# A change to a kernel

A Trainium2 kernel in raw Bass. Each change is traced through the code before it is run; then its result is given, and at the end why.

## The inputs

From the reference program:

~~~python
kernel_name = 'mk_decoder_preln_d1_seqx_r4_41ae4d'
~~~

The reference program's inputs, by name, type and shape:

~~~text
x: float32 [8, 512, 256]
ctx_1024: float32 [8, 64, 256]
mask_SxS2_ik1: int32 [512, 64]
L0_attn_w_q: float32 [16, 64, 256]
L0_attn_w_k: float32 [16, 64, 256]
L0_attn_w_v: float32 [16, 64, 256]
L0_attn_w_o: float32 [1024, 256]
L0_xattn_Wq: float32 [256, 256]
L0_xattn_bq: float32 [256]
L0_xattn_Wk: float32 [256, 256]
L0_xattn_bk: float32 [256]
L0_xattn_Wv: float32 [256, 256]
L0_xattn_bv: float32 [256]
L0_ffn_w1_w: float32 [1024, 256]
L0_ffn_w1_s: float32 [1024]
L0_ffn_w2_w: float32 [1024, 256]
L0_ffn_w2_s: float32 [1024]
L0_ffn_h1_w: float32 [1024, 1024]
L0_ffn_h1_s: float32 [1024]
L0_ffn_h2_w: float32 [1024, 1024]
L0_ffn_h2_s: float32 [1024]
L0_ffn_w3_w: float32 [256, 1024]
L0_ffn_w3_s: float32 [256]
~~~

## The kernel

This version passes the check below. Parts that the changes do not touch are left out, as marked.

~~~python
import concourse.bass as bass
from concourse import mybir
from contextlib import ExitStack
class Chan:
    def __init__(self, sem, step=1):
        self.sem, self.step, self.n = sem, step, 0
class Queues:
    def __init__(self):
        self.q = {k: [] for k in ("tensor", "vector", "scalar", "gpsimd", "sync")}
        self.seen = {k: {} for k in self.q}
    def wait(self, eng, events):
        for ev in events:
            if ev is None:
                continue
            ch, n = ev
            if self.seen[eng].get(ch, 0) < n:
                self.seen[eng][ch] = n
                self.q[eng].append(lambda e, ch=ch, n=n: e.wait_ge(ch.sem, n))
    def put(self, eng, fn, waits=(), sig=None):
        self.wait(eng, waits)
        if sig is None:
            self.q[eng].append(fn)
            return None
        sig.n += sig.step
        self.q[eng].append(lambda e: fn(e).then_inc(sig.sem, sig.step))
        return (sig, sig.n)
class Ring:
    def __init__(self, tiles):
        self.tiles, self.free, self.i = tiles, [[] for _ in tiles], -1
    def ready(self):
        return self.free[(self.i + 1) % len(self.tiles)] is not None
    def take(self):
        self.i += 1
        k = self.i % len(self.tiles)
        f, self.free[k] = self.free[k], None
        assert f is not None
        return k, self.tiles[k], f
B, T, C, H = 8, 512, 256, 16
NT = 4
S2 = 64
NEG = -1e30
DX, DN, DL, LAG = 2, 1, 1, 2
# ... lines 43 to 48 stand in the diff
    put = Q.put
    root = ExitStack()
    x1_d = nc.dram_tensor("x1_scratch", (B, T, C), f32, kind="Internal").ap()
    x2_d = nc.dram_tensor("x2_scratch", (B, T, C), f32, kind="Internal").ap()
    h_d = nc.dram_tensor("h_scratch", (B, 8, 128, T), f32, kind="Internal").ap()
    sems = {}
    def chan(name, step=1):
        if name not in sems:
            sems[name] = Chan(root.enter_context(nc.semaphore(name)), step)
        return sems[name]
    def dma(dst, src, name, waits=()):
        return put("sync", lambda e: e.dma_start(dst, src), waits, chan(name, 16))
    psum = [root.enter_context(nc.psum_tensor(f"bank{i}", [128, 512], f32)) for i in range(8)]
    def sbf(cx, name, shape, dt=f32):
        return cx.enter_context(nc.sbuf_tensor(name, shape, dt))
    ident = sbf(root, "ident", [128, 128])
    identr = sbf(root, "identr", [128, 128], f32r)
    s_c = chan("s_const")
    e0 = put("gpsimd", lambda e: e.memset(ident[:, :], 0.0), (), s_c)
    e_id = put("gpsimd", lambda e: e.affine_select(out=ident[:, :], in_=ident[:, :], compare_op=ALU.not_equal,
               fill=1.0, base=0, pattern=[[-1, 128]], channel_multiplier=1), [e0], s_c)
    e_idr = put("scalar", lambda e: e.activation(identr[:, :], ident[:, :], ACT.Copy), [e_id], chan("s_identr"))
    def copy(eng, dst, src, waits, sig, scale=1.0):
        if eng == "scalar":
            return put(eng, lambda e: e.activation(dst, src, ACT.Copy, scale=scale), waits, sig)
        return put(eng, lambda e: e.tensor_scalar(dst, src, scale, 1.0, ALU.mult, ALU.mult), waits, sig)
# ... lines 75 to 81 stand in the diff
            k, st, free = ring.take()
            e_ld = dma(st[:, 0:m], src[:, a:a + m], f"s_wld{k}", list(free) + list(waits))
            if scale != 1.0:
                e_ld = put("gpsimd", lambda e, st=st, m=m: e.tensor_scalar(
                    st[:, 0:m], st[:, 0:m], scale, 1.0, ALU.mult, ALU.mult), [e_ld], chan("s_wscale"))
            e_hi = copy(eng[0], dst_hi[:, a:a + m], st[:, 0:m], [e_ld] + list(waits), chan("s_whi_" + eng[0]))
            e_lo = minus(eng[1], dst_lo[:, a:a + m], st[:, 0:m], dst_hi[:, a:a + m], [e_hi],
# ... lines 89 to 95 stand in the diff
        return put("tensor", lambda e: e.matmul(dst, wlo, xhi, start=False, stop=last), (), sig)
    def layernorm(tag, x, xn, small, waits, free):
        st = small[:, :, 0:6]
        mv = small[:, :, 6:8]
        rs = small[:, :, 8:9]
        s = chan("s_ln")
        for t in range(NT):
            ev = put("vector", lambda e, t=t: e.bn_stats(st[:, t, :], x[:, t, :]), list(waits) + list(free), s)
        for t in range(NT):
            ev = put("vector", lambda e, t=t: e.bn_aggr(mv[:, t, :], st[:, t, :]), [ev], s)
        ev = put("vector", lambda e: e.tensor_scalar(rs, mv[:, :, 1:2], EPS, None, ALU.add), [ev], s)
        ev = put("gpsimd", lambda e: e.tensor_tensor(rs, rs, half[:, :].rearrange("p (t o) -> p t o", o=1), ALU.pow),
                 [ev, e_half], chan("s_rstd"))
        for t in range(NT):
            ev2 = put("vector", lambda e, t=t: e.tensor_scalar(xn[:, t, :], x[:, t, :], mv[:, t, 0:1], rs[:, t, :],
                      ALU.subtract, ALU.mult), [ev], s)
        return ev2
    def transpose_split(xn, e_xn, XT, free, ring, j, later=None, then=None):
        k, bank, bf = ring.take()
        for t in range(NT):
            ev = put("tensor", lambda e, t=t: e.transpose(bank[:, t * 128:t * 128 + 128],
                     xn[:, t, j * 128:j * 128 + 128], ident[:, :]), [e_xn, e_id] + list(bf),
                     chan("s_xnT") if t == NT - 1 else None)
        e_hi = copy("scalar", XT[:, 0, j, :], bank[:, :], [ev] + list(free), chan("s_xhi"))
        def rest():
            e_lo = minus("vector", XT[:, 1, j, :], bank[:, :], XT[:, 0, j, :], [e_hi] + list(free), chan("s_xlo"))
            ring.free[k] = [e_lo]
            if then:
                then(e_lo)
            return e_lo
        return later(1, rest) if later else rest()
    half = sbf(root, "half", [128, NT])
    e_half = put("gpsimd", lambda e: e.memset(half[:, :], -0.5), (), s_c)
    cx = ExitStack()
    cmask = sbf(cx, "cmask", [128, 128])
    cmaskr = sbf(cx, "cmaskr", [128, 128], f32r)
    e0 = put("gpsimd", lambda e: e.memset(cmask[:, :], 0.0), (), s_c)
    e0 = put("gpsimd", lambda e: e.affine_select(out=cmask[:, :], in_=cmask[:, :], compare_op=ALU.is_ge, fill=NEG,
             base=0, pattern=[[-1, 128]], channel_multiplier=1), [e0], s_c)
    e_cm = put("scalar", lambda e: e.activation(cmaskr[:, :], cmask[:, :], ACT.Copy), [e0], chan("s_identr"))
# ... lines 136 to 139 left out
    XTb = [sbf(cx, f"XT{i}", [128, 2, 2, 512], f32r) for i in range(2)]
    Kb = Ring([sbf(cx, f"K{i}", [128, 2, 512], f32r) for i in range(2)])
    Qb = Ring([sbf(cx, f"Qz{i}", [128, 2, 2, 512], f32r) for i in range(2)])
    Vb = Ring([sbf(cx, f"V{i}", [128, NT, 4, 256], f32r) for i in range(2)])
    Pb = Ring([sbf(cx, f"P{i}", [128, 1280]) for i in range(2)])
    PTb = Ring([sbf(cx, f"PT{i}", [128, 2, 1280], f32r) for i in range(2)])
    Yb = Ring([sbf(cx, f"Y{i}", [128, 2, 512], f32r) for i in range(4)])
    Yf = Ring([sbf(cx, "Yf0", [128, 512])])
    tmpb = Ring([sbf(cx, "ytmp", [128, 512])])
    xb = [sbf(cx, f"x{i}", [128, NT, 256]) for i in range(2)]
    xn = sbf(cx, "xn", [128, NT, 256])
    small = sbf(cx, "lnsmall", [128, NT, 9])
    stats = [sbf(cx, f"stats{i}", [128, 12]) for i in range(4)]
    stage = Ring([Pb.tiles[0][:, 0:1024], Pb.tiles[1][:, 0:1024], xb[1][:, :, :].rearrange("p t c -> p (t c)")])
    x_in = A["x"].rearrange("b (t p) c -> b p t c", p=128)
    x1_v = x1_d.rearrange("b (t p) c -> b p t c", p=128)
    x2_v = x2_d.rearrange("b (t p) c -> b p t c", p=128)
    out_v = out.rearrange("b (t p) c -> b p t c", p=128)
    Sr = Ring([psum[i] for i in (0, 1, 2)])
    Tr = Ring([psum[i] for i in (3, 4)])
    Or = Ring([psum[5]])
    Gr = Ring([psum[i] for i in (6, 7)])
    e_x = {0: dma(xb[0][:, :, :], x_in[0], "s_xld0")}
    flat = lambda w, i: w[:, i, :, :].rearrange("p k f -> p (k f)")
    e_wq = split_weight(stage, flat(Wq, 0), flat(Wq, 1), A["wq"], 2048, scale=0.125)
    e_wk = split_weight(stage, flat(Wk, 0), flat(Wk, 1), A["wk"], 2048)
    e_wv = split_weight(stage, flat(Wv, 0), flat(Wv, 1), A["wv"], 2048)
    e_wo = split_weight(stage, flat(Wo, 0), flat(Wo, 1), A["wo"], 2048)
    for i in range(2):
        Pb.free[i] = list(stage.free[i])
    e_x1free = list(stage.free[2])
    for i, q in enumerate(Qb.tiles):
        for a, (lo_p, hi_p) in enumerate(((64, 128), (0, 64))):
# ... lines 173 to 177 left out
    def defer(n, fn):
        due.append((slot[0] + n, fn))
# ... lines 180 to 183 left out
        for _, fn in now:
# ... lines 185 to 190 left out
        for _ in range(n):
# ... lines 192 to 200 left out
    e_XT, XT_free, e_xacc = {}, [[], []], {}
# ... lines 202 to 217 left out
    e_xn, e_st1 = {}, {}
    def proj(P, which):
        b, p = P // 8, P % 8
        def go():
            X = XTb[b % 2]
            until(lambda: len(e_XT.get(b, ())) == 2 and Gr.ready())
            W, ew = (Wq, e_wq) if which == "q" else (Wk, e_wk)
            k, bank, bf = Gr.take()
            fs = slice(p * 128, p * 128 + 128)
            for c in range(2):
                ev = mm3(bank[:, :], W[:, 0, c, fs], W[:, 1, c, fs], X[:, 0, c, :], X[:, 1, c, :],
                         c == 0, c == 1, list(bf) + e_XT[b] + ew, chan("s_qk") if c == 1 else None)
            if which == "k":
                kb, Kt, kf = Kb.take()
                e1 = copy("scalar", Kt[:, 0, :], bank[:, :], [ev] + list(kf), chan("s_qkhi"))
                def rest():
                    e2 = minus("vector", Kt[:, 1, :], bank[:, :], Kt[:, 0, :], [e1], chan("s_qklo"))
                    pairK[P] = (kb, Kt, e2)
                    Gr.free[k] = [e2]
            else:
                qb, Qt, qf = Qb.take()
                for a in range(2):
                    r = slice(64 * a, 64 * a + 64)
                    e1 = copy("scalar", Qt[r, a, 0, :], bank[r, :], [ev, e_qz] + list(qf), chan("s_qkhi"))
                def rest():
                    for a in range(2):
                        r = slice(64 * a, 64 * a + 64)
                        e2 = minus("vector", Qt[r, a, 1, :], bank[r, :], Qt[r, a, 0, :], [e1, e_qz] + list(qf),
                                   chan("s_qklo"))
                    pairQ[P] = (qb, Qt, e2)
                    Gr.free[k] = [e2]
            defer(1, rest)
            if P % 8 == 7 and which == "q":
                XT_free[b % 2] = [ev]
        return ((which, P), go)
    def vproj(Hf, t):
        b, hh = Hf // 2, Hf % 2
        def go():
            until(lambda: len(e_XT.get(b, ())) == 2 and Gr.ready() and Vb.ready() | (t > 0))
            if t == 0:
                halfV[Hf] = [*Vb.take(), None]
            kb, Vt, vf, _ = halfV[Hf]
            X = XTb[b % 2]
            k, bank, bf = Gr.take()
            ts = slice(t * 128, t * 128 + 128)
            fs = slice(hh * 512, hh * 512 + 512)
            for c in range(2):
                ev = mm3(bank[:, :], X[:, 0, c, ts], X[:, 1, c, ts], Wv[:, 0, c, fs], Wv[:, 1, c, fs],
                         c == 0, c == 1, list(bf) + e_XT[b] + e_wv, chan("s_v") if c == 1 else None)
            src = bank[:, :].rearrange("p (q a d) -> p q a d", q=4, a=2)
            v4 = Vt[:, t, :, :].rearrange("p q (s d) -> p q s d", d=64)
            e1 = copy("scalar", v4[:, :, 0:4:3, :], src, [ev] + list(vf), chan("s_vhi"))
            def rest():
                e2 = minus("vector", v4[:, :, 1:3, :], src, v4[:, :, 0:4:3, :], [e1] + list(vf), chan("s_vlo"))
                Gr.free[k] = [e2]
                halfV[Hf][3] = e2
            defer(1, rest)
        return (("v", Hf, t), go)
    Yslot = {}
    def oproj(Qr, tt):
        b = Qr // 4
        def go():
            until(lambda: 2 * Qr + 1 in Yslot and Gr.ready())
            k, bank, bf = Gr.take()
            for t in (2 * tt, 2 * tt + 1):
                o = bank[:, (t % 2) * 256:(t % 2) * 256 + 256]
                ts = slice(t * 128, t * 128 + 128)
                for i in range(2):
                    P = 2 * Qr + i
                    yk, Yt, ey = Yslot[P]
                    ev = mm3(o, Yt[:, 0, ts], Yt[:, 1, ts], Wo[:, 0, P % 8, :], Wo[:, 1, P % 8, :],
                             i == 0, i == 1, list(bf) + [ey] + e_wo, chan("s_o") if i == 1 else None)
            if tt == 1:
                for i in range(2):
                    Yb.free[Yslot[2 * Qr + i][0]] = [ev]
            xt = xb[b % 2][:, 2 * tt:2 * tt + 2, :].rearrange("p t c -> p (t c)")
            e2 = put("vector", lambda e: e.tensor_tensor(xt, xt, bank[:, :], ALU.add), [ev, e_xn[b]]
                     + ([e_xacc[b, tt]] if (b, tt) in e_xacc else []), chan("s_xacc"))
            Gr.free[k] = [e2]
            e_xacc[b, tt] = e2
            if Qr % 4 == 3 and tt == 1:
                e_st1[b] = dma(x1_v[b], xb[b % 2][:, :, :], f"s_x1st{b % 2}", [e2])
        return (("o", Qr, tt), go)
    OFF = {0: 0, 1: 512, 3: 896, 2: 1024}
    POFF = {3: 0, 2: 512, 1: 896, 0: 1152}
    hd = {}
    def scores(g, i):
        P, a = g // 2, g % 2
        if i == 3:
            need(("q", P)), need(("k", P))
            until(lambda: P in pairQ and P in pairK and Pb.ready())
            pk, Pt, pf = Pb.take()
# ... lines 310 to 314 left out
        k, bank, bf = Sr.take()
# ... lines 316 to 319 left out
        ev = put("tensor", lambda e: e.matmul(bank[:, n - 128:n], identr[:, :], cmaskr[:, :], start=False,
                 stop=True), [e_idr, e_cm], chan("s_S"))
# ... lines 322 to 324 left out
        st = stats[g % 4]
        e1 = put("vector", lambda e: e.tensor_reduce(st[:, i:i + 1], bank[:, 0:n], AX.X, ALU.max, negate=True),
                 [ev] + ([hd[g - 4]["norm"][0]] if g >= 4 else []), chan("s_max"))
        _, Pt, pf = d["P"]
        def rest():
            e2 = put("scalar", lambda e: e.activation(Pt[:, POFF[i]:POFF[i] + n], bank[:, 0:n], ACT.Exp,
                     bias=st[:, i:i + 1], scale=1.0, accum_out=st[:, 4 + i:5 + i]), [e1] + list(pf), chan("s_exp"))
# ... lines 332 to 336 left out
    def normalise(g, i0):
        d = hd[g]
        st = stats[g % 4]
# ... lines 340 to 349 left out
    def transposes(g, u):
        d = hd[g]
        pk, Pt, _ = d["P"]
# ... lines 353 to 356 left out
        tk, PTt, tf = d["PT"]
        k, bank, bf = Tr.take()
        base = OFF[GROUPS[u][0]]
        at = 0
# ... lines 361 to 366 left out
        e1 = copy("scalar", PTt[:, 0, base:base + at], bank[:, 0:at], [ev] + list(tf), chan("s_pthi"))
# ... lines 368 to 374 left out
        if u == 2:
            Pb.free[pk] = [ev]
    def av(g):
# ... lines 378 to 380 left out
        vb, Vt, _, evv = halfV[Hf]
        tk, PTt, _ = d["PT"]
        until(lambda: len(d["pt_ev"]) == 4 and Or.ready() and tmpb.ready() and (a or Yf.ready()))
        k, bank, bf = Or.take()
        n = 0
        for j in range(4):
            w = Vt[:, j, P % 4, a * 128:a * 128 + 128]
            for part in range(2):
                n += 1
                sl = slice(OFF[j], OFF[j] + 512 - 128 * j)
                ev = put("tensor", lambda e, j=j, w=w, part=part, sl=sl, n=n: e.matmul(
                    bank[:, 128 * j:512], w, PTt[:, part, sl], start=n == 1, stop=n == 8),
                    list(bf) + [evv, d["pt_ev"][j]], chan("s_av") if n == 8 else None)
        PTb.free[tk] = [ev]
        if g % 8 == 7:
            Vb.free[vb] = [ev]
        main, other = (slice(0, 64), slice(64, 128)) if a == 0 else (slice(64, 128), slice(0, 64))
        xk, tm, xf = tmpb.take()
        e1 = put("scalar", lambda e: e.activation(tm[main, :], bank[other, :], ACT.Copy), [ev] + list(xf),
                 chan("s_ytmp"))
# ... lines 401 to 405 left out
        def rest():
            e2 = put("vector", lambda e: e.tensor_tensor(Yt[main, :], bank[main, :], tm[main, :], ALU.add),
                     [e1] + list(yfree), chan("s_y"))
            Or.free[k] = [e2]
            tmpb.free[xk] = [e2]
            if a == 1:
                defer(1, lambda: split_y(e2))
        def split_y(e2):
            ok, Yo, of = Yb.take()
            e3 = copy("gpsimd", Yo[:, 0, :], Yt[:, :], [e2] + list(of), chan("s_yhi"))
            e4 = minus("gpsimd", Yo[:, 1, :], Yt[:, :], Yo[:, 0, :], [e3], chan("s_ylo"))
# ... lines 417 to 419 left out
    NG = B * H
# ... lines 421 to 424 left out
    for g in range(NG + LAG):
        P, a = g // 2, g % 2
        cur, prev = g < NG, 1 <= g <= NG
        if cur and a == 0:
# ... lines 429 to 431 left out
            if P % 8 == 2 and b + 1 < B:
                bg += ln1(b + 1)
            Hf = P // 4 + 1
            if Hf < 2 * B:
                bg.append(vproj(Hf, P % 4))
# ... lines 437 to 439 left out
                continue
            if item[0] == "S" and cur:
                scores(g, int(item[1]))
            elif item[0] == "T" and prev:
                transposes(g - 1, int(item[1]))
            elif item == "AV" and g >= LAG:
                av(g - LAG)
                if (g - LAG) % 4 == 3:
                    bg += [oproj((g - LAG) // 4, 0), oproj((g - LAG) // 4, 1)]
            tick()
    run_bg(len(bg))
    until(lambda: not due)
    cx.close()
    phase = [(chan(n), chan(n).n) for n in sems if sems[n].n]
    cx = ExitStack()
# ... lines 455 to 483 stand in the diff
    e_xw = []
    for i, n in enumerate(("xwk", "xwv", "xwq")):
# ... lines 486 to 499 stand in the diff
            ev = mm3(bank[:, :], XW[0][:, 0, c, m * 128:m * 128 + 128], XW[0][:, 1, c, m * 128:m * 128 + 128],
# ... lines 501 to 512 stand in the diff
        for c in range(2):
# ... lines 514 to 530 stand in the diff
        d = X[b]
        d["xn"] = xns.take()
# ... lines 533 to 544 stand in the diff
        d["e_q"] = []
        for m in range(2):
            k, bank, bf = G8.take()
# ... lines 548 to 554 stand in the diff
            G8.free[k] = [e1]
            e2 = copy("scalar", qtt[:, 0, m, :], qt[:, m, :], [e1] + d["qT"][2], chan("s_xqhi"))
            e3 = minus("gpsimd", qtt[:, 1, m, :], qt[:, m, :], qtt[:, 0, m, :], [e2] + d["qT"][2], chan("s_xqlo"))
            d["e_q"].append(e3)
        qf.free[d["qf"][0]] = [e3]
        XTs.free[d["XT"][0]] = [ev]
    def xa_s(b):
        d = X[b]
        k, bank, bf = G8.take()
        qtt = d["qT"][1]
        ks = slice(b * 64, b * 64 + 64)
        for t in range(4):
            ts = slice(t * 128, t * 128 + 128)
            for c in range(2):
                ev = mm3(bank[:, t * 64:t * 64 + 64], qtt[:, 0, c, ts], qtt[:, 1, c, ts], kT[:, 0, c, ks],
# ... lines 570 to 589 stand in the diff
        for t in range(4):
            e4 = put("gpsimd", lambda e, t=t: e.tensor_scalar(pt[:, t, o:o + 64], pt[:, t, o:o + 64],
# ... lines 592 to 646 stand in the diff
    s3b = sbf(root, "s3b", [128, 256])
    xs = Ring([sbf(cx, f"xf{i}", [128, NT, 256]) for i in range(2)])
    xns = Ring([sbf(cx, f"xnf{i}", [128, NT, 256]) for i in range(1)])
    XTs = Ring([sbf(cx, f"XTf{i}", [128, 2, 2, 512], f32r) for i in range(2)])
# ... lines 651 to 663 stand in the diff
        d["x"] = xs.take()
        d["e_x"] = dma(d["x"][1][:, :, :], x2_v[b], f"s_xf{d['x'][0]}", d["x"][2] + [e_x2[b]])
    def f_ln(b):
        d = F[b]
        d["xn"] = xns.take()
        d["sm"] = sm2.take()
        d["e_xn"] = layernorm("l3", d["x"][1], d["xn"][1], d["sm"][1], [d["e_x"]], d["xn"][2] + d["sm"][2])
        sm2.free[d["sm"][0]] = [d["e_xn"]]
        xs.free[d["x"][0]] = [d["e_xn"]]
    def f_xt(b):
        d = F[b]
        d["XT"] = XTs.take()
        d["e_XT"] = [transpose_split(d["xn"][1], d["e_xn"], d["XT"][1], d["XT"][2], G8, j) for j in range(2)]
        xns.free[d["xn"][0]] = d["e_XT"]
    e_H = [None] * 8
    H_free = [[] for _ in range(8)]
    def f_w(b, m):
        d = F[b]
        Xt = d["XT"][1]
        ms = slice(m * 128, m * 128 + 128)
# ... lines 684 to 692 stand in the diff
            XTs.free[d["XT"][0]] = [ev2]
        gk, g_, gf = gt.take()
        e1 = put("scalar", lambda e: e.activation(g_[:, :], bk1[:, :], ACT.Silu, scale=s1c[:, 0, m:m + 1]),
                 [ev1] + list(gf), chan("s_silu"))
        G8.free[k1] = [e1]
        hk, h_, hf = ht.take()
        e2 = put("vector", lambda e: e.scalar_tensor_tensor(h_[:, :], bk2[:, :], s1c[:, 1, m:m + 1], g_[:, :],
                 ALU.mult, ALU.mult), [ev2, e1] + list(hf), chan("s_h"))
        G8.free[k2] = [e2]
        gt.free[gk] = [e2]
        e3 = copy("scalar", Hb[:, 0, m, :], h_[:, :], [e2] + H_free[m], chan("s_hhi"))
# ... lines 704 to 721 stand in the diff
        ok, o_, of = go_.take()
        e1 = put("scalar", lambda e: e.activation(o_[:, :], bank[:, :], ACT.Gelu, scale=s1c[:, 2, m:m + 1]),
                 [ev] + list(of), chan("s_gelu"))
        G8.free[k] = [e1]
        e_hst[b, m] = dma(h_d[b, m], o_[:, :], f"s_hst{ok}", [e1])
        go_.free[ok] = [e_hst[b, m]]
        return ev
    f_load(0)
    f_ln(0)
    f_xt(0)
    f_load(1)
    e_hw_last = [None] * 8
# ... lines 734 to 739 stand in the diff
                f_load(b + 2)
        for m in range(8):
# ... lines 742 to 791 stand in the diff
            e1 = put("vector", lambda e, t=t: e.tensor_tensor(o_[:, t * 256:t * 256 + 256],
                     bank[:, t * 256:t * 256 + 256], s3b[:, :], ALU.mult), [ev, e_s3] + list(of), chan("s_fs"))
        G8.free[k] = [e1]
        xk, xt, _, ex = xg[b]
        xv = xt[:, 2 * tt:2 * tt + 2, :].rearrange("p t c -> p (t c)")
        e2 = put("vector", lambda e: e.tensor_tensor(o_[:, :], o_[:, :], xv, ALU.add), [e1, ex], chan("s_fs"))
        e3 = dma(out_v[b][:, 2 * tt:2 * tt + 2, :].rearrange("p t c -> p t c"),
                 o_[:, :].rearrange("p (t c) -> p t c", t=2), f"s_final{ok}", [e2])
# ... lines 800 to 814 stand in the diff
        g_out(b, 0)
        g_out(b, 1)
    cx.close()
    Q.wait("sync", [(c, c.n) for n, c in sems.items() if n[:-1] in ("s_final", "s_x1st", "s_x2st", "s_hst")])
    with nc.Block() as block:
        @block.sync
        def _(e):
            for f in Q.q["sync"]:
                f(e)
        @block.gpsimd
        def _(e):
            for f in Q.q["gpsimd"]:
                f(e)
        @block.scalar
        def _(e):
            for f in Q.q["scalar"]:
                f(e)
        @block.vector
        def _(e):
            for f in Q.q["vector"]:
                f(e)
        @block.tensor
        def _(e):
            for f in Q.q["tensor"]:
                f(e)
    root.close()
def kernel(**inputs):
# ... lines 842 to 845 left out
    I = {k: np.asarray(v) for k, v in inputs.items()}
# ... lines 847 to 853 left out
    a = {
# ... lines 855 to 864 left out
        "ctxT": I["ctx_1024"].reshape(512, 256).T.reshape(2, 128, 512).transpose(1, 0, 2),
        "mask": I["mask_SxS2_ik1"].reshape(4, 128, 64).transpose(1, 0, 2).reshape(128, 256),
        "w1": kt(I["L0_ffn_w1_w"]),
        "w2": kt(I["L0_ffn_w2_w"]),
        "h1": mkt(I["L0_ffn_h1_w"]),
        "h2": mkt(I["L0_ffn_h2_w"]),
        "w3": kt(I["L0_ffn_w3_w"]),
        "sc": np.stack([col(I[f"L0_ffn_{n}_s"]) for n in ("w1", "w2", "h1", "h2")], 1),
# ... lines 873 to 878 left out
    out = nc.dram_tensor("out_0", (B, T, C), _mybir.dt.float32, kind="ExternalOutput").ap()
# ... lines 880 to 882 left out
~~~

## The check

Each version is built for the chip and then run in the instruction-level simulator with its race detector on. The run must end, and the outputs must be finite and agree with the reference within bounds. A version can fail by a data race, a semaphore race, a deadlock, NaN or inf, wrong values, a read of memory that it has not written, or a refusal by the build. The simulator fills memory that was never written with NaN and refuses most reads of bytes that still belong to an earlier tile. The race detector takes semaphore waits and drains, with what follows from them, as order. Queue order serves between TensorE's matmuls and transposes, except in the row-tile case below; on another engine it does not order a compute instruction's write after an earlier compute instruction's read, whatever the distance. It also counts as data races, when nothing orders them, two engines on one PSUM bank and 32-partition quadrant, reads included; two matmuls from different row tiles of one tiling mode into one bank and quadrant; and two Pool instructions in which different Q7 cores both read or both write the same 16 partitions, the cores being counted from each operand's start partition. A wait on an engine's compute instruction covers its earlier compute instructions. Most reads of SBUF or PSUM bytes last written under another tensor's name are refused, padding included.

## Change 1, to the kernel above

~~~diff
--- before.py
+++ after.py
@@ -43,6 +43,7 @@
 ORDER = ("S3", "T0", "AV", "S2", "T1", "S1", "bg", "T2", "S0", "bg")
 EPS = 1e-5
 def program(nc, A, out):
+    RMAX = bass.bass_isa.ReduceOp.max
     f32, f32r, i32 = mybir.dt.float32, mybir.dt.float32r, mybir.dt.int32
     ACT, ALU, AX = mybir.ActivationFunctionType, mybir.AluOpType, mybir.AxisListType
     Q = Queues()
@@ -75,7 +76,7 @@
     def minus(eng, dst, a, b, waits, sig):
         return put(eng, lambda e: e.tensor_tensor(dst, a, b.bitcast(f32), ALU.subtract), waits, sig)
     stage_n = [0]
-    def split_weight(ring, dst_hi, dst_lo, src, n, scale=1.0, waits=(), eng=("scalar", "vector")):
+    def split_weight(ring, dst_hi, dst_lo, src, n, scale=1.0, waits=(), eng=("scalar", "vector"), rest_max=None):
         evs = []
         for a in range(0, n, 1024):
             m = min(1024, n - a)
@@ -89,7 +90,19 @@
                          chan("s_wlo_" + eng[1]))
             ring.free[k] = [e_lo]
             evs += [e_lo]
+            if rest_max is not None:
+                tile, at, _ = rest_max
+                c, rest_max[1] = at, at + 1
+                rest_max[2] = put("vector", lambda e, c=c, a=a, m=m: e.tensor_reduce(
+                    tile[:, c:c + 1], dst_lo[:, a:a + m].bitcast(f32), AX.X, ALU.max, apply_absolute_value=True),
+                    [e_lo], chan("s_restmax"))
         return evs
+    def rest_flag(rest_max, flag, name):
+        tile, n, ev = rest_max
+        e1 = put("vector", lambda e: e.tensor_reduce(flag[:, 0:1], tile[:, 0:n], AX.X, ALU.max), [ev],
+                 chan("s_restmax"))
+        return put("gpsimd", lambda e: e.partition_all_reduce(flag[:, 1:2], flag[:, 0:1], 128, RMAX), [e1],
+                   chan(name))
     def mm3(dst, whi, wlo, xhi, xlo, first, last, waits, sig):
         put("tensor", lambda e: e.matmul(dst, whi, xhi, start=first, stop=False), waits)
         put("tensor", lambda e: e.matmul(dst, whi, xlo, start=False, stop=False))
@@ -455,29 +468,30 @@
     w1 = sbf(root, "w1", [128, 2, 2, 1024], f32r)
     w2 = sbf(root, "w2", [128, 2, 2, 1024], f32r)
     s1c = sbf(root, "s1c", [128, 4, 8])
+    hw = sbf(root, "hw", [128, 2, 8, 1024], f32r)
+    rmax = [sbf(root, f"rmax{i}", [128, 16]) for i in range(2)]
+    flag = [sbf(root, f"flag{i}", [128, 2]) for i in range(2)]
     XW = [sbf(cx, f"XW{i}", [128, 2, 2, 256], f32r) for i in range(3)]
-    ctf = sbf(cx, "ctf", [128, 2, 512])
     ctr = sbf(cx, "ctr", [128, 2, 2, 512], f32r)
-    kf = sbf(cx, "kf", [128, 2, 512])
     kT = sbf(cx, "kT", [128, 2, 2, 512], f32r)
-    vf_ = sbf(cx, "vf", [128, 4, 256])
     vT = sbf(cx, "vT", [128, 4, 2, 256], f32r)
     bqk = sbf(cx, "bqk", [128, 2, 2])
     bvb = sbf(cx, "bvb", [128, 256])
     mi = sbf(cx, "mi", [128, 256], i32)
     m01 = sbf(cx, "m01", [128, 256])
     mneg = sbf(cx, "mneg", [128, 256])
-    xs = Ring([sbf(cx, f"xs{i}", [128, NT, 256]) for i in range(3)])
+    xs = Ring([sbf(cx, f"xs{i}", [128, NT, 256]) for i in range(2)])
+    xr = Ring([sbf(cx, f"xr{i}", [128, NT, 256]) for i in range(2)])
     xns = Ring([sbf(cx, f"xns{i}", [128, NT, 256]) for i in range(2)])
-    XTs = Ring([sbf(cx, f"XTs{i}", [128, 2, 2, 512], f32r) for i in range(2)])
-    qf = Ring([sbf(cx, f"qf{i}", [128, 2, 512]) for i in range(1)])
-    qT = Ring([sbf(cx, f"qT{i}", [128, 2, 2, 512], f32r) for i in range(2)])
+    XTs = Ring([sbf(cx, "XTs0", [128, 2, 2, 512], f32r)])
+    qf = Ring([sbf(cx, "qf0", [128, 2, 512])])
+    qT = Ring([sbf(cx, "qT0", [128, 2, 2, 512], f32r)])
     sf = Ring([sbf(cx, f"sf{i}", [128, 4, 64]) for i in range(2)])
     pf2 = [sbf(cx, f"pf{i}", [128, 4, 128]) for i in range(2)]
     pT = Ring([sbf(cx, f"pT{i}", [128, 2, 512], f32r) for i in range(2)])
     sm2 = Ring([sbf(cx, f"sm{i}", [128, NT, 9]) for i in range(2)])
     st2 = Ring([sbf(cx, f"st{i}", [128, 12]) for i in range(2)])
-    stage = Ring([sbf(cx, f"stg{i}", [128, 1024]) for i in range(3)])
+    stage = Ring([sbf(cx, f"stg{i}", [128, 1024]) for i in range(2)])
     for e in Q.q:
         Q.wait(e, phase)
     G8 = Ring(psum)
@@ -486,14 +500,20 @@
         e_xw.append(split_weight(stage, flat(XW[i], 0), flat(XW[i], 1), A[n], 512))
     e_small = [dma(bqk[:, :, :], A["bqk"], "s_bqk"), dma(bvb[:, :], A["bv"].broadcast_to([128, 256]), "s_bvb"),
                dma(mi[:, :], A["mask"], "s_mask"), dma(s1c[:, :, :], A["sc"], "s_sc")]
-    ect = dma(ctf[:, :, :], A["ctxT"], "s_ctx")
-    e1 = copy("scalar", ctr[:, 0, :, :], ctf[:, :, :], [ect], chan("s_cthi"))
-    e_ct = minus("vector", ctr[:, 1, :, :], ctf[:, :, :], ctr[:, 0, :, :], [e1], chan("s_ctlo"))
+    def scratch(n):
+        k, t, free = stage.take()
+        return k, t[:, :].rearrange("p (a n) -> p a n", a=n), free
+    ck, ctf, cf = scratch(2)
+    ect = dma(ctf, A["ctxT"], "s_ctx", cf)
+    e1 = copy("scalar", ctr[:, 0, :, :], ctf, [ect], chan("s_cthi"))
+    e_ct = minus("vector", ctr[:, 1, :, :], ctf, ctr[:, 0, :, :], [e1], chan("s_ctlo"))
+    stage.free[ck] = [e_ct]
     e1 = put("vector", lambda e: e.tensor_scalar(m01[:, :], mi[:, :], 0.0, None, ALU.not_equal), [e_small[2]],
              chan("s_m"))
     e_m = put("vector", lambda e: e.tensor_scalar(mneg[:, :], m01[:, :], 1.0, 1e9, ALU.subtract, ALU.mult), [e1],
               chan("s_m"))
     ek = []
+    ck, kf, cf = scratch(2)
     for m in range(2):
         k, bank, bf = G8.take()
         for c in range(2):
@@ -501,12 +521,14 @@
                      ctr[:, 0, c, :], ctr[:, 1, c, :], c == 0, c == 1, e_xw[0] + [e_ct],
                      chan("s_xk") if c else None)
         e1 = put("vector", lambda e, m=m, bank=bank: e.tensor_scalar(kf[:, m, :], bank[:, :], bqk[:, 1, m:m + 1], None,
-                 ALU.add), [ev, e_small[0]], chan("s_xkf"))
+                 ALU.add), [ev, e_small[0]] + list(cf), chan("s_xkf"))
         G8.free[k] = [e1]
         e2 = copy("scalar", kT[:, 0, m, :], kf[:, m, :], [e1], chan("s_xkhi"))
         e3 = minus("vector", kT[:, 1, m, :], kf[:, m, :], kT[:, 0, m, :], [e2], chan("s_xklo"))
         ek.append(e3)
+    stage.free[ck] = [e3]
     ev_ = []
+    ck, vf_, cf = scratch(4)
     for w in range(4):
         k, bank, bf = G8.take()
         ws = slice(w * 128, w * 128 + 128)
@@ -514,17 +536,18 @@
             ev = mm3(bank[:, 0:256], ctr[:, 0, c, ws], ctr[:, 1, c, ws], XW[1][:, 0, c, :], XW[1][:, 1, c, :],
                      c == 0, c == 1, e_xw[1] + [e_ct], chan("s_xv") if c else None)
         e1 = put("vector", lambda e, w=w, bank=bank: e.tensor_tensor(vf_[:, w, :], bank[:, 0:256], bvb[:, :], ALU.add),
-                 [ev, e_small[1]], chan("s_xvf"))
+                 [ev, e_small[1]] + list(cf), chan("s_xvf"))
         G8.free[k] = [e1]
         e2 = copy("scalar", vT[:, w, 0, :], vf_[:, w, :], [e1], chan("s_xvhi"))
         ev_.append(minus("vector", vT[:, w, 1, :], vf_[:, w, :], vT[:, w, 0, :], [e2], chan("s_xvlo")))
+    stage.free[ck] = [ev_[-1]]
     for i in range(2):
         e_pz = put("gpsimd", lambda e, i=i: e.memset(pf2[i][:, :, :], 0.0), (), s_c)
     pf_free = [[e_pz], [e_pz]]
-    X = {}
+    X = [{} for _ in range(B)]
     e_x2 = {}
     def xa_load(b):
-        d = X[b] = {}
+        d = X[b]
         d["x"] = xs.take()
         d["e_x"] = dma(d["x"][1][:, :, :], x1_v[b], f"s_xs{d['x'][0]}", d["x"][2])
     def xa_ln(b):
@@ -533,12 +556,14 @@
         d["sm"] = sm2.take()
         d["e_xn"] = layernorm("l2", d["x"][1], d["xn"][1], d["sm"][1], [d["e_x"]], d["xn"][2] + d["sm"][2])
         sm2.free[d["sm"][0]] = [d["e_xn"]]
+        xs.free[d["x"][0]] = [d["e_xn"]]
+    def xa_t(b):
+        d = X[b]
+        d["XT"] = XTs.take()
+        d["e_XT"] = [transpose_split(d["xn"][1], d["e_xn"], d["XT"][1], d["XT"][2], G8, j) for j in range(2)]
+        xns.free[d["xn"][0]] = d["e_XT"]
     def xa_q(b):
         d = X[b]
-        d["XT"] = XTs.take()
-        es = [transpose_split(d["xn"][1], d["e_xn"], d["XT"][1], d["XT"][2], G8, j) for j in range(2)]
-        xns.free[d["xn"][0]] = es
-        d["e_XT"] = es
         d["qf"] = qf.take()
         d["qT"] = qT.take()
         Xt = d["XT"][1]
@@ -548,7 +573,7 @@
             ms = slice(m * 128, m * 128 + 128)
             for c in range(2):
                 ev = mm3(bank[:, :], XW[2][:, 0, c, ms], XW[2][:, 1, c, ms], Xt[:, 0, c, :], Xt[:, 1, c, :],
-                         c == 0, c == 1, list(bf) + es + e_xw[2], chan("s_xq") if c else None)
+                         c == 0, c == 1, list(bf) + d["e_XT"] + e_xw[2], chan("s_xq") if c else None)
             qt, qtt = d["qf"][1], d["qT"][1]
             e1 = put("vector", lambda e, m=m, bank=bank, qt=qt: e.tensor_scalar(
                 qt[:, m, :], bank[:, :], bqk[:, 0, m:m + 1], None, ALU.add), [ev] + d["qf"][2], chan("s_xqf"))
@@ -570,20 +595,27 @@
                          kT[:, 1, c, ks], c == 0, c == 1, list(bf) + d["e_q"] + ek,
                          chan("s_xS") if (t == 3 and c == 1) else None)
         qT.free[d["qT"][0]] = [ev]
-        sk, st_, sfree = sf.take()
+        d["sf"] = sf.take()
+        sk, st_, sfree = d["sf"]
         s4 = st_[:, :, :].rearrange("p t k -> p (t k)")
         e1 = put("vector", lambda e: e.tensor_tensor(s4, bank[:, 0:256], m01[:, :], ALU.mult), [ev, e_m] + list(sfree),
                  chan("s_xs1"))
         G8.free[k] = [e1]
         e1 = put("vector", lambda e: e.tensor_tensor(s4, s4, mneg[:, :], ALU.add), [e1], chan("s_xs1"))
-        tk, stt, stf = st2.take()
+        d["st"] = st2.take()
+        stt = d["st"][1]
         e1 = put("vector", lambda e: e.tensor_reduce(stt[:, 0:4], st_[:, :, :], AX.X, ALU.max, negate=True),
-                 [e1] + list(stf), chan("s_xs1"))
+                 [e1] + list(d["st"][2]), chan("s_xs1"))
+        d["e_s"] = e1
+    def xa_e(b):
+        d = X[b]
+        sk, st_, _ = d["sf"]
+        tk, stt, _ = d["st"]
         pt = pf2[b % 2]
         o = 64 * (b % 2)
         for t in range(4):
             e2 = put("scalar", lambda e, t=t: e.activation(pt[:, t, o:o + 64], st_[:, t, :], ACT.Exp,
-                     bias=stt[:, t:t + 1], scale=1.0, accum_out=stt[:, 4 + t:5 + t]), [e1] + pf_free[b % 2],
+                     bias=stt[:, t:t + 1], scale=1.0, accum_out=stt[:, 4 + t:5 + t]), [d["e_s"]] + pf_free[b % 2],
                      chan("s_xe"))
         sf.free[sk] = [e2]
         e3 = put("vector", lambda e: e.reciprocal(stt[:, 8:12], stt[:, 4:8]), [e2], chan("s_xr"))
@@ -592,55 +624,63 @@
                      stt[:, 8 + t:9 + t], 1.0, ALU.mult, ALU.mult), [e3], chan("s_xn"))
         st2.free[tk] = [e4]
         d["e_p"] = e4
-    def xa_o(b):
+    def xa_pt(b):
         d = X[b]
+        d["xr"] = xr.take()
+        d["e_xr"] = dma(d["xr"][1][:, :, :], x1_v[b], f"s_xr{d['xr'][0]}", d["xr"][2])
         pt = pf2[b % 2]
         k, bank, bf = G8.take()
         for t in range(4):
-            ev = put("tensor", lambda e, t=t, bank=bank: e.transpose(bank[:, t * 128:t * 128 + 128], pt[:, t, :],
-                     ident[:, :]),
-                     list(bf) + [d["e_p"]], chan("s_xpT") if t == 3 else None)
+            ev = put("tensor", lambda e, t=t: e.transpose(bank[:, t * 128:t * 128 + 128], pt[:, t, :],
+                     ident[:, :]), list(bf) + [d["e_p"]], chan("s_xpT") if t == 3 else None)
         pf_free[b % 2] = [ev]
-        pk, ptt, pfr = pT.take()
+        d["pT"] = pT.take()
+        pk, ptt, pfr = d["pT"]
         e1 = copy("scalar", ptt[:, 0, :], bank[:, :], [ev] + list(pfr), chan("s_xphi"))
         e2 = minus("vector", ptt[:, 1, :], bank[:, :], ptt[:, 0, :], [e1], chan("s_xplo"))
         G8.free[k] = [e2]
+        d["e_pT"] = e2
+    def xa_o(b):
+        d = X[b]
+        pk, ptt, _ = d["pT"]
         w = b // 2
-        xk, xt, _ = d["x"]
+        xk, xt, _ = d["xr"]
         es = []
         for tt in range(2):
             k, bank, bf = G8.take()
             for t in range(2):
                 ts = slice((2 * tt + t) * 128, (2 * tt + t) * 128 + 128)
                 ev = mm3(bank[:, t * 256:t * 256 + 256], ptt[:, 0, ts], ptt[:, 1, ts], vT[:, w, 0, :], vT[:, w, 1, :],
-                         True, True, list(bf) + [e2, ev_[w]], chan("s_xo") if t else None)
+                         True, True, list(bf) + [d["e_pT"], ev_[w]], chan("s_xo") if t else None)
             xv = xt[:, 2 * tt:2 * tt + 2, :].rearrange("p t c -> p (t c)")
             e3 = put("vector", lambda e, bank=bank, xv=xv: e.tensor_tensor(xv, xv, bank[:, :], ALU.add),
-                     [ev, d["e_xn"]], chan("s_xacc2"))
+                     [ev, d["e_xr"]], chan("s_xacc2"))
             G8.free[k] = [e3]
             es.append(e3)
         pT.free[pk] = [ev]
         e_x2[b] = dma(x2_v[b], xt[:, :, :], f"s_x2st{xk}", es)
-        xs.free[xk] = [e_x2[b]]
-    xa_load(0)
-    xa_load(1)
-    xa_ln(0)
-    xa_q(0)
-    for b in range(B):
-        if b + 2 < B:
-            xa_load(b + 2)
-        if b + 1 < B:
-            xa_ln(b + 1)
-        xa_s(b)
-        if b + 1 < B:
-            xa_q(b + 1)
-        xa_o(b)
-    e_w1 = split_weight(stage, flat(w1, 0), flat(w1, 1), A["w1"], 2048, eng=("gpsimd", "gpsimd"))
-    e_w2 = split_weight(stage, flat(w2, 0), flat(w2, 1), A["w2"], 2048, eng=("gpsimd", "gpsimd"))
+        xr.free[xk] = [e_x2[b]]
+    rm = [rmax[0], 0, None]
+    hwf = lambda i, m: hw[:, i, m, :]
+    e_h1 = []
+    weights = [lambda: e_w1.extend(split_weight(stage, flat(w1, 0), flat(w1, 1), A["w1"], 2048, rest_max=rm)),
+               lambda: e_w2.extend(split_weight(stage, flat(w2, 0), flat(w2, 1), A["w2"], 2048, rest_max=rm))]
+    weights += [lambda m=m: e_h1.append(split_weight(stage, hwf(0, m), hwf(1, m), A["h1"][m], 1024, rest_max=rm))
+                for m in range(8)]
+    e_w1, e_w2 = [], []
+    STAGES = [xa_load, xa_ln, xa_t, xa_q, xa_s, xa_e, xa_pt, xa_o]
+    for s in range(B + len(STAGES) - 1):
+        for k in reversed(range(len(STAGES))):
+            if 0 <= s - k < B:
+                STAGES[k](s - k)
+        if s >= 1 and weights:
+            weights.pop(0)()
+    for w in weights:
+        w()
+    e_f1 = rest_flag(rm, flag[0], "s_flag")
     cx.close()
     phase = [(chan(n), chan(n).n) for n in sems if sems[n].n]
     cx = ExitStack()
-    hw = sbf(root, "hw", [128, 2, 8, 1024], f32r)
     w3 = sbf(root, "w3", [128, 2, 8, 256], f32r)
     Hb = sbf(root, "Hb", [128, 2, 8, 512], f32r)
     stage = Ring([sbf(root, f"stgf{i}", [128, 1024]) for i in range(2)])
@@ -651,13 +691,40 @@
     sm2 = Ring([sbf(cx, f"smf{i}", [128, NT, 9]) for i in range(1)])
     gt = Ring([sbf(cx, f"gt{i}", [128, 512]) for i in range(2)])
     ht = Ring([sbf(cx, f"ht{i}", [128, 512]) for i in range(2)])
+    hl_tiles = [sbf(cx, f"hl{i}", [128, 512]) for i in range(3)]
+    ot = Ring([sbf(cx, f"ot{i}", [128, 512]) for i in range(2)])
     go_ = Ring([sbf(cx, f"go{i}", [128, 512]) for i in range(2)])
     for e in Q.q:
         Q.wait(e, phase)
     e_s3 = dma(s3b[:, :], A["s3"].broadcast_to([128, 256]), "s_s3")
     G8 = Ring(psum)
-    hwf = lambda i, m: hw[:, i, m, :]
-    e_h1 = [split_weight(stage, hwf(0, m), hwf(1, m), A["h1"][m], 1024) for m in range(8)]
+    regs = [None]
+    def load_flag(i, ev):
+        def go(e):
+            if regs[0] is None:
+                regs[0] = e.alloc_register("low_parts")
+            e.reg_load(regs[0], flag[i][0:1, 1:2].bitcast(i32))
+        put("tensor", go, [ev])
+    def product(parts, waits, last_sig, lo_first):
+        n = len(parts)
+        def mm(e, dst, w, x, start, stop):
+            a, b = (w, x) if lo_first else (x, w)
+            return e.matmul(dst, a, b, start=start, stop=stop)
+        for i, (dst, wh, wl, xh, xl, ws) in enumerate(parts):
+            put("tensor", lambda e, dst=dst, wh=wh, xh=xh, i=i: mm(e, dst, wh, xh, i == 0, False),
+                list(waits) + list(ws))
+            if i < n - 1:
+                put("tensor", lambda e, dst=dst, wh=wh, xl=xl: mm(e, dst, wh, xl, False, False))
+        def low(e):
+            with e.If_ne(regs[0], 0):
+                for dst, wh, wl, xh, xl, _ in parts:
+                    mm(e, dst, wl, xh, False, False)
+        put("tensor", low)
+        dst, wh, wl, xh, xl, _ = parts[-1]
+        return put("tensor", lambda e: mm(e, dst, wh, xl, False, True), (), last_sig)
+    load_flag(0, e_f1)
+    rm = [rmax[1], 0, None]
+    e_w3 = split_weight(stage, flat(w3, 0), flat(w3, 1), A["w3"], 2048, rest_max=rm)
     F = {}
     def f_load(b):
         d = F[b] = {}
@@ -684,9 +751,8 @@
         res = []
         for W, ew in ((w1, e_w1), (w2, e_w2)):
             k, bank, bf = G8.take()
-            for c in range(2):
-                ev = mm3(bank[:, :], W[:, 0, c, ms], W[:, 1, c, ms], Xt[:, 0, c, :], Xt[:, 1, c, :], c == 0, c == 1,
-                         list(bf) + d["e_XT"] + ew, chan("s_gu") if c else None)
+            ev = product([(bank[:, :], W[:, 0, c, ms], W[:, 1, c, ms], Xt[:, 0, c, :], Xt[:, 1, c, :], ())
+                          for c in range(2)], list(bf) + d["e_XT"] + ew, chan("s_gu"), True)
             res.append((k, bank, ev))
         (k1, bk1, ev1), (k2, bk2, ev2) = res
         if m == 7:
@@ -704,18 +770,15 @@
         e4 = minus("vector", Hb[:, 1, m, :], h_[:, :], Hb[:, 0, m, :], [e3] + H_free[m], chan("s_hlo"))
         ht.free[hk] = [e4]
         e_H[m] = e4
-    def hidden(m, e_h, name):
+    def hidden(m, e_h, src, e_in):
         k, bank, bf = G8.take()
-        for c in range(8):
-            cs = slice(c * 128, c * 128 + 128)
-            ev = mm3(bank[:, :], hw[:, 0, m, cs], hw[:, 1, m, cs], Hb[:, 0, c, :], Hb[:, 1, c, :], c == 0, c == 7,
-                     list(bf) + [e_H[c]] + e_h[m], chan("s_hid") if c == 7 else None)
-            if m == 7:
-                H_free[c] = [ev]
+        sl = [slice(c * 128, c * 128 + 128) for c in range(8)]
+        ev = product([(bank[:, :], hw[:, 0, m, sl[c]], hw[:, 1, m, sl[c]], src[0][:, c, :], src[1][:, c, :],
+                       [e_in[c]]) for c in range(8)], list(bf) + e_h[m], chan("s_hid"), True)
         return k, bank, ev
     e_hst = {}
     def f_h(b, m):
-        k, bank, ev = hidden(m, e_h1, "h1")
+        k, bank, ev = hidden(m, e_h1, (Hb[:, 0], Hb[:, 1]), e_H)
         if m == 7:
             for c in range(8):
                 H_free[c] = [ev]
@@ -734,6 +797,7 @@
     for b in range(B):
         for m in range(8):
             f_w(b, m)
+        e_gu_last = (chan("s_gu"), chan("s_gu").n)
         if b + 1 < B:
             f_ln(b + 1)
             if b + 2 < B:
@@ -742,50 +806,45 @@
             e_hw_last[m] = f_h(b, m)
             if m == 4 and b + 1 < B:
                 f_xt(b + 1)
-    e_h2 = [split_weight(stage, hwf(0, m), hwf(1, m), A["h2"][m], 1024, waits=[e_hw_last[m]],
-            eng=("gpsimd", "vector")) for m in range(8)]
-    e_w3 = split_weight(stage, flat(w3, 0), flat(w3, 1), A["w3"], 2048, eng=("gpsimd", "vector"))
-    phase = [(chan(n), chan(n).n) for n in ("s_hst0", "s_hst1", "s_gelu", "s_hlo", "s_hid", "s_gu")]
-    cx.close()
-    cx = ExitStack()
     Gb = [w[:, :, :, :].rearrange("p a k f -> p (a k f)").rearrange("p (c n) -> p c n", c=8) for w in (w1, w2)]
-    hl = Ring([sbf(cx, f"hl{i}", [128, 512]) for i in range(4)])
-    xs = Ring([sbf(cx, f"xg{i}", [128, NT, 256]) for i in range(2)])
-    gt = Ring([sbf(cx, f"gg{i}", [128, 512]) for i in range(2)])
-    ot = Ring([sbf(cx, f"ot{i}", [128, 512]) for i in range(2)])
-    for e in Q.q:
-        Q.wait(e, phase)
     e_G = [None] * 8
-    G_free = [[] for _ in range(8)]
+    G_free = [[e_gu_last] for _ in range(8)]
+    hl = Ring([t[:, :] for t in hl_tiles])
     def g_load(b, m):
         k, t, f = hl.take()
-        e0 = dma(t[:, :], h_d[b, m], f"s_hl{k}", list(f) + [e_hst[b, m]])
-        e1 = copy("gpsimd", Hb[:, 0, m, :], t[:, :], [e0] + H_free[m], chan("s_h2hi"))
-        e2 = minus("vector", Hb[:, 1, m, :], t[:, :], Hb[:, 0, m, :], [e1] + H_free[m], chan("s_h2lo"))
+        e0 = dma(t, h_d[b, m], f"s_hl{k}", list(f) + [e_hst[b, m]])
+        e1 = copy("gpsimd", Gb[0][:, m, :], t, [e0] + G_free[m], chan("s_h2hi"))
+        e2 = minus("vector", Gb[1][:, m, :], t, Gb[0][:, m, :], [e1] + G_free[m], chan("s_h2lo"))
         hl.free[k] = [e2]
-        e_H[m] = e2
+        e_G[m] = e2
+    for m in range(8):
+        g_load(0, m)
+    e_h2 = [split_weight(stage, hwf(0, m), hwf(1, m), A["h2"][m], 1024, waits=[e_hw_last[m]],
+            eng=("scalar", "vector"), rest_max=rm) for m in range(8)]
+    load_flag(1, rest_flag(rm, flag[1], "s_flag"))
     def g_h(m):
-        k, bank, ev = hidden(m, e_h2, "h2")
+        k, bank, ev = hidden(m, e_h2, Gb, e_G)
+        if m == 7:
+            for c in range(8):
+                G_free[c] = [ev]
         gk, g_, gf = gt.take()
         e1 = put("scalar", lambda e: e.activation(g_[:, :], bank[:, :], ACT.Gelu, scale=s1c[:, 3, m:m + 1]),
                  [ev] + list(gf), chan("s_gelu2"))
         G8.free[k] = [e1]
-        e2 = copy("gpsimd", Gb[0][:, m, :], g_[:, :], [e1] + G_free[m], chan("s_ghi"))
-        e3 = minus("vector", Gb[1][:, m, :], g_[:, :], Gb[0][:, m, :], [e2] + G_free[m], chan("s_glo"))
+        e2 = copy("gpsimd", Hb[:, 0, m, :], g_[:, :], [e1] + H_free[m], chan("s_ghi"))
+        e3 = minus("vector", Hb[:, 1, m, :], g_[:, :], Hb[:, 0, m, :], [e2] + H_free[m], chan("s_glo"))
         gt.free[gk] = [e3]
-        e_G[m] = e3
+        e_H[m] = e3
     xg = {}
     def g_out(b, tt):
         k, bank, bf = G8.take()
         for t in range(2):
             ts = slice((2 * tt + t) * 128, (2 * tt + t) * 128 + 128)
-            for c in range(8):
-                ev = mm3(bank[:, t * 256:t * 256 + 256], Gb[0][:, c, ts], Gb[1][:, c, ts], w3[:, 0, c, :],
-                         w3[:, 1, c, :], c == 0, c == 7, list(bf) + [e_G[c]] + e_w3,
-                         chan("s_out") if (t == 1 and c == 7) else None)
+            ev = product([(bank[:, t * 256:t * 256 + 256], w3[:, 0, c, :], w3[:, 1, c, :], Hb[:, 0, c, ts],
+                           Hb[:, 1, c, ts], [e_H[c]]) for c in range(8)], list(bf) + e_w3, chan("s_out"), False)
         if tt == 1:
             for c in range(8):
-                G_free[c] = [ev]
+                H_free[c] = [ev]
         ok, o_, of = ot.take()
         es = []
         for t in range(2):
@@ -800,15 +859,11 @@
         ot.free[ok] = [e3]
         if tt == 1:
             xs.free[xk] = [e2]
-    for m in range(8):
-        g_load(0, m)
     for b in range(B):
         k, t, f = xs.take()
-        xg[b] = (k, t, f, dma(t[:, :, :], x2_v[b], f"s_xg{k}", list(f) + [e_x2[b]]))
+        xg[b] = (k, t, f, dma(t[:, :, :], x2_v[b], f"s_xf{k}", list(f) + [e_x2[b]]))
         for m in range(8):
             g_h(m)
-        if b:
-            pass
         if b + 1 < B:
             for m in range(8):
                 g_load(b + 1, m)
~~~

### Trace

1. The hunks, in the diff's order.
 - `RMAX` is a constant.
 - `split_weight` gains `rest_max`, a vector `tensor_reduce` of `dst_lo` into one column of `rmax`.
 - `rest_flag` reduces those columns to `flag[:,0:1]`, then a Pool `partition_all_reduce` writes `flag[:,1:2]`.
 - Cross phase: `hw`, `rmax` and `flag` go to root. `ctf`, `kf` and `vf_` become slots of `stage`. Rings `xs`, `XTs`, `qT` and `stage` shrink, and `xr` is new.
 - The cross-attention loop becomes eight stages with weight loads between them.
 - FFN phase: `hl_tiles` and `ot` are added; `load_flag` and `product` put the low-weight matmuls under `If_ne`.
 - `hidden`, `g_load`, `g_h` and `g_out` swap the roles of `Hb` and `Gb`. The middle `cx.close()` and its phase waits go, and x2 reloads use `s_xf{k}`.

2. Space, cross phase. Printed root tensors take `ident`+`identr` 1024, `half` 16, `w1`+`w2` 32768, `s1c` 128, `hw` 65536, `rmax` 128 and `flag` 16, which is 99616 bytes. In cx, `XW` is 12288, `ctr`, `kT` and `vT` 24576, `bqk` 16, and `bvb`, `mi`, `m01` and `mneg` 4096. `xs`, `xr`, `xns` and `XTs` take 32768, `qf` 4096, `qT` 8192, `sf` 2048, `pf` 4096, `pT` 8192, `sm` 288, `st` 96 and `stage` 8192. That is 108944, for a total of 208560. The Trainium skill's SBUF page gives about 208 KiB usable, so about 4300 remain. Rounding the few small tensors to 32 bytes costs under 200.

3. Space, FFN phase. Root is 99616 + `w3` 16384 + `Hb` 32768 + `stgf` 8192 + `s3b` 1024 = 157984. In cx, `xs` 8192, `xns` 4096, `XTs` 16384, `smf` 144, `gt` 4096, `ht` 4096, `hl` 6144, `ot` 4096 and `go_` 4096 give 51344. The total is 209328, leaving about 3500. It fits as far as the printed allocations go.

4. Does `rmax` overflow, or is a column unwritten? `w1` and `w2` each make two chunks and `h1` makes eight, so columns 0 to 11 are filled. The second list gets `w3` 2 + `h2` 8 = 10. `tile[:, 0:n]` reads exactly 12 and 10 of 16 columns. Each reduce waits `[e_lo]`, and `rest_flag` waits for the last one, which covers the earlier vector ones.

5. Scratch slots. The `XW` loads use stage slots 0, 1, 0. `ctf` takes 1 and its DMA waits `cf`. `kf` takes 0, and its writer waits `list(cf)`, the `e_lo` of the third load. `vf_` takes 1 after `e_ct`. The frees `[e3]` and `[ev_[-1]]` are vector events whose instructions wait for the scalar reads. The views of 2×512 and 4×256 both cover 1024 elements under the `stg` name. Closed.

6. Does a one-slot ring assert in the pipeline? Stages run in reverse order at each step s. At s=3, `xa_q(0)` frees `XTs`, then `xa_t(1)` takes it. At s=4, `xa_s(0)` frees `qT`, then `xa_q(1)` takes it. `xs` slot 0 is taken by `xa_load(0)`, freed by `xa_ln(0)` at s=1 and retaken at s=2. `sf` and `st` are taken in `xa_s(b)` and released one step later in `xa_e(b)`. `pf_free[b%2]` is set by `xa_pt(b)` before `xa_e(b+2)`. `xr` and `pT` are taken in `xa_pt` and freed in `xa_o`. At the end, s=14 runs `xa_o(7)`. No take meets None.

7. Is the residual still ordered? `xs` is released after `e_xn`, so `xa_pt` reloads x1 into `xr`, waiting for the slot's x2 store. The add waits `d["e_xr"]`, and the store waits both adds. x1 in DRAM was stored before the phase wait, which covers every semaphore. The removed residual read needs nothing further.

8. Lambda capture. `xa_pt` drops `bank=bank`, but `bank` is taken once there. In `xa_e`, `pt`, `stt`, `st_` and `o` are fixed locals. The `weights` lambdas name `e_w1` and `e_w2`, which are bound before the first call, and `m` is bound by default. Ten entries are popped at s=1 to 10.

9. `product` for n=2: wh0·xh0 (start), wh0·xl0, wh1·xh1, then conditionally wl0·xh0 and wl1·xh1, then wh1·xl1 with stop and the increment. Every term of `mm3` appears once, and only `i == 0` starts. The signal is outside the branch, so its count is the same either way. The Trainium skill's TensorE page says matmuls complete in program order, so the last one stands for the conditional ones too. For `g_out`, `lo_first=False` gives lhsT=`Hb` and rhs=`w3`, the old orientation. In its bank, the t=0 group closes before t=1 starts and clears the bits.

10. Can the flag be wrongly zero? The absolute maximum is zero only if every low part is zero, and the skipped products are then zero. Bits read as i32 are non-zero for any positive float. `load_flag(0)` sits behind the phase wait containing `s_flag`; `load_flag(1)` waits for 2 on `s_flag`. The second load precedes the `g_h` matmuls in the tensor queue, after all `f_h` ones. One register serves both on one in-order sequencer, and `If_ne` takes the register itself.

11. `w1`/`w2` reused as `Gb`. Low `w1` was read by the reduces in the cross phase, behind the phase wait. The matmuls of b=7 are covered by `e_gu_last`, taken after `f_w(7,7)`. `G_free` starts there, so both the Pool copy and the vector subtract wait. At `g_h(7)`, `G_free` becomes the last hidden matmul before `g_load(b+1, ·)`. The size is 2·2·1024 = 8·512.

12. `Hb` in the second half: `g_h(0)` writes with `H_free[0]`, the b=7 `f_h(7)` event, and that matmul follows all reads. Later `g_out(b,1)` resets it. `hw` is refilled with `waits=[e_hw_last[m]]`, on the DMA, the high copy and the low subtract alike.

13. Rings across the removed phase. `xs` serves b=6,7 in slots 0,1; the reload of g b=0 waits slot 0's `e_xn`, and b=2 waits the add of `g_out(0,1)`. `s_xf{k}` therefore never has two DMAs in flight. `gt` holds a vector event. `hl` and `ot` are fresh behind the phase wait. `hl` slot 0 returns at m=3 after the subtract. In the sync queue these loads follow all `h_d` stores, so no cycle forms.

14. Operands of the new instructions: the Pool reduce touches SBUF only, fp32, ordered after the vector write. The Trainium skill does not say whether `partition_all_reduce` needs further setup, nor how the tensor sequencer's register load is checked, so a build refusal remains a small risk.

15. No fault follows from the printed lines. The riskiest new access is the overwriting of `w1`/`w2` by `g_load(0, m)`, closed by `G_free = [[e_gu_last] for _ in range(8)]`. The forecast is a pass, with residual doubt on the tight space and the new Pool and register instructions.

Verdict before the run: it passes the check (chance of passing: 79 in 100).

### Result

The version failed with a semaphore race.

~~~text
SemaphoreRace: DVE (I-9834) waits for semaphore $156 s_xs1 >= 96, which can be met by SP (I-165) (incremented it to 96) and also by DVE (I-9833) (incremented it to 112): on hardware the wait may pass after either.
~~~

## Trying a fix

The name `s_xs1` belongs to two streams: `xa_load` forms it from `f"s_xs{d['x'][0]}"` for slot 1, and `xa_s` signals `chan("s_xs1")` from three vector instructions. `chan` returns one channel with step 16. Loads 1 and 3 and `xa_s(0)` bring the planned count to 80. At s=5 the reversed stages plan `xa_s(1)` as 96, 112, 128 and only then `xa_load(5)` as 144. That load waits only for `e_xn` of batch 3, through the new `xs.free[d["x"][0]] = [d["e_xn"]]`, so SP can raise 80 to 96 first and the multiply then makes 112. The add's wait for 96 could pass before its multiply. The streams need separate semaphores. Renaming the load covers both slots in one line and keeps the pipeline. No other printed numbered name matches a fixed one.

~~~diff
--- before.py
+++ after.py
@@ -550,5 +550,5 @@
         d = X[b]
         d["x"] = xs.take()
-        d["e_x"] = dma(d["x"][1][:, :, :], x1_v[b], f"s_xs{d['x'][0]}", d["x"][2])
+        d["e_x"] = dma(d["x"][1][:, :, :], x1_v[b], f"s_xsld{d['x'][0]}", d["x"][2])
     def xa_ln(b):
         d = X[b]
~~~

`s_xs1` now counts only vector instructions, in steps of 1, so no load can stand in for the multiply. Each `s_xsld` semaphore has one load in flight, since a slot's next load waits for the `e_xn` that followed the previous one. The phase waits gather the new names from `sems`. The cost is one more semaphore, well within the printed numbering's likely room. The later flag, register and branch code may still hold a fault that this message hid. Chance of passing: 80 in 100.

The patched version passed the check.

The pass confirms that separate semaphores remove the race and that the flag, register and branch code meets the check; the patched version was not run on a chip. The patch cures the fault; it writes no new wait into the code and costs one more semaphore. The forecast's room for it was a guess. `chan` still merges equal names silently and ignores the second `step`; a check there would guard the rest.

## Why change 1 failed

The deciding rule, settled from the tools' source, is that an increment which a wait did not count, and which could stand in for one that it counted, is safe only when it is ordered after the wait or after the increments that the wait counted. Load(5) was ordered after neither.

In the first kernel the ring had three slots, so load(4) was the next on slot 1. It waited for `e_x2[1]`, hence for `xa_s(0)` and `xa_s(1)`, and later waits counted it.

A chip could be harmed: the order of the vector queue alone does not make a read after a write safe, as measured on trn2, so the add could read stale values of the multiply's output.

The trace in hindsight. No step visited the semaphore names of `xa_load` and `xa_s` together. Step 6 recorded that slot 0 is "freed by `xa_ln(0)` at s=1 and retaken at s=2", and step 7 said "The removed residual read needs nothing further". Both checked the tile's data, while the DMA's increment also lost its order after the `xa_s` work.

Step 13 tested `s_xf{k}` for DMAs in flight but did not expand `f"s_xs{d['x'][0]}"`. Putting 1 into it gives the literal in `chan("s_xs1")`, and `if name not in sems` shows that the two share one counter.

The byte totals in steps 2 and 3 recount correctly. Step 12's "the low subtract alike" is wrong: the subtract in `split_weight` waits only for `[e_hi]`, and is ordered after `e_hw_last[m]` through the high copy, so no race comes of it. Step 15's "No fault follows from the printed lines" does not hold. Its doubt about space and new instructions pointed elsewhere; the patched version keeps both and passes.

To carry over. When a change takes an order away from an instruction that increments a semaphore, for instance by releasing a DMA's buffer earlier, expand every formatted semaphore name and look for another user of the same name. Then check, for each wait that does not count the increment, that the increment is ordered after the wait or after the increments that the wait counted.
